# A change to a kernel

A Trainium2 kernel in raw Bass. Each change is traced through the code before it is run; then its result is given, and at the end why.

## The inputs

From the reference program:

~~~python
kernel_name = 'mk_lm_tower_d2_tok_ids256_r4_8cbc64'
~~~

The reference program's inputs, by name, type and shape:

~~~text
x: int32 [1, 2048]
L0_tok_leaf_ids: int32 [2048, 8]
L0_tok_op_ids: int32 [2048, 7]
L0_tok_comp_emb: float32 [256, 64]
L0_tok_op_emb: float32 [64, 64]
L0_tok_W_bin: float32 [192, 64]
L0_tok_b_bin: float32 [64]
L0_tok_gamma: float32 [64]
L0_tok_beta: float32 [64]
L0_attn_Wq: float32 [4, 64, 64]
L0_attn_Wk: float32 [4, 64, 64]
L0_attn_Wv: float32 [4, 64, 64]
L0_attn_Wo: float32 [4, 64, 64]
L0_attn_bo: float32 [4, 64]
L0_attn_g1: float32 [4, 64]
L0_attn_b1: float32 [4, 64]
L0_attn_W1: float32 [4, 64, 256]
L0_attn_bf1: float32 [4, 256]
L0_attn_W2: float32 [4, 256, 64]
L0_attn_bf2: float32 [4, 64]
L0_attn_g2: float32 [4, 64]
L0_attn_b2: float32 [4, 64]
L0_ffn_ln_w: float32 [64]
L0_ffn_ln_b: float32 [64]
L0_ffn_W: float32 [64, 64]
L0_ffn_b: float32 [64]
L1_attn_w_qkv: float32 [64, 192]
L1_attn_w_proj: float32 [64, 64]
L1_attn_b_proj: float32 [64]
L1_attn_slopes: float32 [8]
L1_ffn_gamma: float32 [64]
L1_ffn_beta: float32 [64]
L1_ffn_Wr: float32 [64, 8]
L1_ffn_br: float32 [8]
L1_ffn_W1: float32 [8, 64, 128]
L1_ffn_b1: float32 [8, 128]
L1_ffn_W2: float32 [8, 128, 64]
L1_ffn_b2: float32 [8, 64]
~~~

## The kernel

This version passes the check below. Parts that the changes do not touch are left out, as marked.

~~~python
from contextlib import ExitStack
import concourse.bass as bass
from concourse import mybir
import numpy as np
P = 128
D = 64
S = 2048
HALVES = 2
COLS = S // HALVES
CH = 512
NCH = COLS // CH
NB = COLS // P
NG = 4
GC = COLS // NG
NT = S // P
HEADS = 8
DH = D // HEADS
LAYERS = 4
FF = 256
ITERS = 30
E = 8
HID = 128
LEAVES = 8
SLOTS = 16
EPS = 1e-5
NORM_GAIN = 100.0
HOT_BUFS = 4
# ... lines 28 to 31 left out
ALU = mybir.AluOpType
ACT = mybir.ActivationFunctionType
AX = mybir.AxisListType
WEIGHTS = [
# ... lines 36 to 43 left out
CONSTS = [
# ... lines 45 to 48 left out
LAYER_A = [("wqv", 2 * P), ("wk", P), ("wo", D), ("g1", 1), ("b1", 1), ("bo", 1)]
LAYER_B = [("w1", HALVES * FF), ("w2", 2 * D), ("bf1", 2), ("bf2", 1), ("g2", 1), ("b2", 1)]
def offsets(table):
    out, at = {}, 0
    for name, width in table:
        out[name] = (at, width)
        at += width
    return out, at
W_AT, W_N = offsets(WEIGHTS)
C_AT, C_N = offsets(CONSTS)
A_AT, A_N = offsets(LAYER_A)
B_AT, B_N = offsets(LAYER_B)
LATE = W_AT["dec_q"][0]
def build(nc, token_idx, id_table, weights, consts, layer_a, layer_b, out):
    ctx = ExitStack()
    with ctx:
        def sb(name, shape, dt=F32):
            return ctx.enter_context(nc.sbuf_tensor(name, shape, dt))
        def sem(name):
            return ctx.enter_context(nc.semaphore(name))
# ... lines 69 to 72 left out
        def W(name):
            at, n = W_AT[name]
            return wt[:, at:at + n]
        def C(name):
            at, n = C_AT[name]
            return ct[:, at:at + n]
        def A(name):
            at, n = A_AT[name]
            return la[:, at:at + n]
        def B(name):
            at, n = B_AT[name]
            return lb[:, at:at + n]
        def big(name):
            return sb(name, [P, COLS])
        def chunk(t, c):
            return t[:, c * CH:(c + 1) * CH]
        def group(t, g):
            return t[:, g * GC:(g + 1) * GC]
        ps = ctx.enter_context(nc.psum_tensor("ps", [P, 8, CH], F32))
        idx = sb("idx", [P, NT], I32)
# ... lines 93 to 118 left out
        def view(k, inner=None):
            t = space[:, k, :]
            return t if inner is None else t.rearrange("p (n w) -> p n w", w=inner)
# ... lines 122 to 136 left out
        q_max = sb("q_max", [P, NT, HEADS])
        q_sh = view(3, D)
        q_e = view(4, D)
        q_sum = sb("q_sum", [P, NT, HEADS])
        q_inv = sb("q_inv", [P, NT, HEADS])
        q_n = view(5, D)
        q_T = view(6)
        k_part = sb("k_part", [P, 2])
        k_own = sb("k_own", [P, 1])
        k_neg = sb("k_neg", [P, 1])
        k_sums = sb("k_sums", [P, 2])
        k_half = sb("k_half", [P, 1])
        k_inv = sb("k_inv", [P, 1])
        ctx_T = sb("ctx_T", [P, D])
        mix = sb("mix", [P, P])
        act_h = sb("act_h", [P, 4, CH])
        f_state = view(0)
        f_tanh = view(1)
        f_mid = view(2)
        f_gate = view(4)
        f_wt = sb("f_wt", [P, P])
        f_w = sb("f_w", [P, 2 * P])
        f_sumsq = sb("f_sumsq", [P, NG, 4])
        f_rstd_sb = sb("f_rstd_sb", [P, NG, 4])
        minus_half = sb("minus_half", [P, 4])
        f_squares = sb("f_squares", [P, NT, D + 1])
        f_tok = view(5)
        f_c = sb("f_c", [P, 1])
        f_c_gain = sb("f_c_gain", [P, 1])
        dq = view(0)
        dk = view(1)
        dqd = view(2)
        q_heads = sb("q_heads", [P, 2, HALVES, HEADS, 2 * P])
        kd_tok = view(3, D)
        dv_tok = view(4, D)
        pick_b = sb("pick_b", [P, E * P], BF16)
        slope_neg = sb("slope_neg", [P, 1])
        row_neg = sb("row_neg", [P, D])
        heads_neg = sb("heads_neg", [P, HEADS])
        q_decay = sb("q_decay", [P, P])
        k_decay = sb("k_decay", [P, D])
        block_decay = sb("block_decay", [P, 1])
        decay = sb("decay", [P, HEADS, P])
# ... lines 180 to 246 left out
        q_shifted = sem("q_shifted")
        q_exped = sem("q_exped")
        q_normed = sem("q_normed")
        q_turned = sem("q_turned")
        q_T_ready = sem("q_T_ready")
        k_summed = sem("k_summed")
        k_total = sem("k_total")
        ctx_ready = sem("ctx_ready")
        ctx_masked = sem("ctx_masked")
        mix_ps = sem("mix_ps")
        mix_ready = sem("mix_ready")
        attn_ready = sem("attn_ready")
        up_ready = sem("up_ready")
        gelu_ready = sem("gelu_ready")
        down_ready = sem("down_ready")
        f_state_ready = sem("f_state_ready")
        f_tanh_ready = sem("f_tanh_ready")
        f_mid_ready = sem("f_mid_ready")
        f_gate_ready = sem("f_gate_ready")
        f_squared = sem("f_squared")
        f_rstd = sem("f_rstd")
        f_products = sem("f_products")
        f_summed = sem("f_summed")
        f_scaled = sem("f_scaled")
        f_turned = sem("f_turned")
        pool_order = sem("pool_order")
        d_qk_ps = sem("d_qk_ps")
        d_kv_ps = sem("d_kv_ps")
        d_q_ready = sem("d_q_ready")
        d_k_ready = sem("d_k_ready")
        d_kv_ready = sem("d_kv_ready")
        d_heads_ready = sem("d_heads_ready")
        d_upd_ps = sem("d_upd_ps")
        d_state_ready = sem("d_state_ready")
        d_scores = sem("d_scores")
        d_scored = sem("d_scored")
        d_block_out = sem("d_block_out")
        d_out_sb = sem("d_out_sb")
        d_proj = sem("d_proj")
        logits_ps = sem("logits_ps")
        gap_ready = sem("gap_ready")
        gap_exped = sem("gap_exped")
        share_ready = sem("share_ready")
# ... lines 290 to 300 left out
        class Order:
            def __init__(self, eng, s):
                self.eng, self.s, self.n, self.loop = eng, s, 0, None
            def did(self, ins):
                ins.then_inc(self.s, 1)
                self.n += 1
            def wait(self):
                n = self.n
                if self.loop is not None:
                    i, base, per = self.loop
                    n = i * per + n
                self.eng.wait_ge(self.s, n)
            def enter(self, i, per):
                self.loop = (i, self.n, per)
            def leave(self, count):
                _, base, per = self.loop
                assert self.n - base == per, self.n - base
                self.n = base + per * count
                self.loop = None
        UNITS = [(1, k, c) for k in range(4) for c in range(NCH)] \
            + [(2, k, c) for k in range(2) for c in range(NCH)] + [(3, 0, c) for c in range(NCH)]
        OP_SLOT = {1: LEAVES, 2: LEAVES + 4, 3: LEAVES + 6}
        KEEP_SLOT = SLOTS - 1
        LEAF_STEPS = [(n, half) for n, u in enumerate(UNITS) if u[0] == 1 for half in range(HALVES)]
        UPPER = [(n, half) for n, u in enumerate(UNITS) if u[0] > 1 for half in range(HALVES)]
        STEPS = len(LEAF_STEPS) + len(UPPER) // 3
        UPPER_FROM = len(LEAF_STEPS) // HALVES
        def sources(step):
            if step < len(LEAF_STEPS):
                n, half = LEAF_STEPS[step]
                _, k, c = UNITS[n]
                return [(slot, half, c) for slot in (2 * k, 2 * k + 1, OP_SLOT[1] + k)]
            q = 3 * (step - len(LEAF_STEPS))
            return [(OP_SLOT[UNITS[n][0]] + UNITS[n][1], half, UNITS[n][2]) for n, half in UPPER[q:q + 3]]
        def steps_for(n):
            return HALVES * (n + 1) if n < UPPER_FROM else len(LEAF_STEPS) + (HALVES * (n - UPPER_FROM) + 1) // 3 + 1
        def hot_row(n, half, row):
            if n < UPPER_FROM:
                return onehot[:, (HALVES * n + half) % HOT_BUFS, row, :]
            return upper_hot[:, HALVES * (n - UPPER_FROM) + half, :]
        def bank(n):
            return ps[:, n, :]
        SUM_BANKS = 3
        def sum_bank(n):
            return bank((3, 4, 7)[n % SUM_BANKS])
        def runs(s, back, ending, t):
            return back > t if ending else not (isinstance(s, int) and s < back)
        block = ctx.enter_context(nc.Block())
        @block.sync
        def _(sp):
            sp.dma_start(idx[:, :], token_idx).then_inc(idx_in, 16)
            sp.dma_start(wt[:, 0:LATE], weights[:, 0:LATE]).then_inc(weights_in, 16)
            sp.dma_start(la[:, :], layer_a[0]).then_inc(layer_a_in, 16)
            sp.dma_start(lb[:, :], layer_b[0]).then_inc(layer_b_in, 16)
            sp.dma_start(wt[:, LATE:W_N], weights[:, LATE:W_N]).then_inc(late_weights_in, 16)
            for i in range(1, LAYERS):
                sp.wait_ge(attn_ready, i * NCH)
                sp.wait_ge(ln_in, i * 2 * NCH + NCH)
                sp.dma_start(la[:, :], layer_a[i]).then_inc(layer_a_in, 16)
                sp.wait_ge(down_ready, i * 8)
                sp.wait_ge(ln_in, i * 2 * NCH + 2 * NCH)
                sp.dma_start(lb[:, :], layer_b[i]).then_inc(layer_b_in, 16)
            sp.wait_ge(final_tok, NCH)
            for half in range(HALVES):
                sp.dma_start(out[0, half * COLS:(half + 1) * COLS, :].rearrange("(j p) d -> p j d", p=P),
                             out_tok[:, :, half * D:(half + 1) * D]).then_inc(stored, 16)
            sp.wait_ge(stored, 16 * HALVES)
        @block.gpsimd
        def _(pool):
# ... lines 370 to 383 left out
            with pool.Fori(0, ITERS) as i:
                for g in range(NG):
                    pool.wait_ge(f_summed, i * NG + (g + 1))
                    nc.gpsimd.tensor_tensor(f_rstd_sb[:, g, :], f_sumsq[:, g, :], minus_half[:, :], ALU.pow).then_inc(f_rstd, 1)
        @block.tensor
        def _(pe):
            def mm(o, l, r, start=True, stop=True, **kw):
                return nc.tensor.matmul(o, l, r, start=start, stop=stop, **kw)
            pe.wait_ge(weights_in, 16)
            pe.wait_ge(consts_in, 16)
            for k, name in enumerate(("wo_T", "wl_T", "wr_T")):
                mm(bank(0)[:, k * P:(k + 1) * P], W(name), C("center"))
            mm(bank(1)[:, 0:1], C("center"), W("tok_b")).then_inc(pe_prep, 1)
            pe.wait_ge(vec_prep, 1)
            for k in range(2):
# ... lines 399 to 408 left out
            for j in range(NB):
                t = ps[:, 3, :].bitcast(BF16)[0:HALVES * SLOTS, j * P:(j + 1) * P]
                last = nc.tensor.transpose(t, ids_b[:, 2 * j:2 * j + 2, :].rearrange("p h s -> p (h s)"), ident_b[:, :])
            last.then_inc(pe_prep, 1)
            pe.wait_ge(act_prep, 2)
            def spread(g):
                if g >= 1:
                    pe.wait_ge(ids_wide_sb, g)
                for b, (slot, half, c) in enumerate(sources(g)):
                    last = mm(bank(b), ident_b[:, half * SLOTS + slot:half * SLOTS + slot + 1].broadcast_to([P, P]), chunk(ids_T, c))
                last.then_inc(ids_wide_ps, 1)
            def passes(n):
                level = UNITS[n][0]
                out = []
                if level == 1:
                    out = [(part[:, v, side * D:(side + 1) * D], 2 * side + v)
                           for part in (leaf_hi, leaf_mid, leaf_lo) for side in range(2) for v in range(2)]
                return out + [(op_hm[:, :], 4), (op_lo[:, :], 4)]
            def gather(n, some, ending):
                for q, (part, row) in enumerate(some):
                    for half in range(HALVES):
                        last = mm(sum_bank(n)[half * D:(half + 1) * D, :], part, hot_row(n, half, row),
                                  UNITS[n][0] == 1 and not ending and q == 0, ending and q == len(some) - 1,
                                  skip_group_check=True)
                        if ending and q == len(some) - 1:
                            last.then_inc(rows_summed, 1)
            def variance(n):
                pe.wait_ge(tree_sq, n + 1)
                mm(bank(5 + n % 2), C("mean"), squares[:, (n % 2) * CH:(n % 2 + 1) * CH]).then_inc(tree_var, 1)
# ... lines 438 to 464 left out
            def centre(n, c):
                pe.wait_ge(ln_in, n * NCH + (c + 1))
                mm(bank(c), C("center"), chunk(x, c)).then_inc(ln_centered, 1)
            def mean_square(n, c):
                pe.wait_ge(ln_squared, n * NCH + (c + 1))
                mm(bank(2 + c), C("mean"), chunk(squares, c)).then_inc(ln_var, 1)
            def ln(n):
                for c in range(NCH):
                    centre(n, c)
                for c in range(NCH):
                    mean_square(n, c)
            ln(0)
            ln(1)
            with pe.Fori(0, LAYERS) as i:
                pe.wait_ge(layer_a_in, i * 16 + 16)
                for c in range(NCH):
                    pe.wait_ge(hn_ready, i * 2 * NCH + (c + 1))
                    mm(bank(c), A("wk"), chunk(hn, c)).then_inc(k_ready, 1)
                    for j in range(4 * c, 4 * c + 4):
                        last = mm(ps[:, 4 + j // 2, (j % 2) * 2 * P:(j % 2 + 1) * 2 * P], hn[:, j * P:(j + 1) * P], A("wqv"))
                        if j % 2 == 1:
                            last.then_inc(qv_ready, 1)
# ... lines 487 to 489 left out
                for c in range(NCH):
                    pe.wait_ge(k_exped, i * NCH + (c + 1))
                    for j in range(4 * c, 4 * c + 4):
                        last = nc.tensor.transpose(ps[:, 2 + c, (j % 4) * P:(j % 4 + 1) * P],
                                                   k_exp[:, j * P:(j + 1) * P], C("ident"))
                    last.then_inc(k_turned, 1)
                def turn_queries(c):
                    pe.wait_ge(q_normed, i * NCH + (c + 1))
                    for j in range(4 * c, 4 * c + 4):
                        last = nc.tensor.transpose(ps[:, 4 + c, (j % 4) * P:(j % 4 + 1) * P],
                                                   q_n[:, 2 * j:2 * j + 2, :].rearrange("p h d -> p (h d)"), C("ident"))
                    last.then_inc(q_turned, 1)
                for c in range(NCH):
                    pe.wait_ge(v_tok_ready, i * 4 + (2 * c + 2))
                    pe.wait_ge(k_tok_ready, i * NCH + (c + 1))
                    for n in range(8 * c, 8 * c + 8):
                        j, half = n // 2, n % 2
                        last = mm(ps[half * D:(half + 1) * D, 0, 0:D], v_tok[:, n, :], k_tok[:, j, half * D:(half + 1) * D],
                                  j == 0, j == NB - 1)
                        if n == NT - 2:
# ... lines 510 to 515 left out
                pe.wait_ge(ctx_masked, i + 1)
                mm(ps[0:D, 2, 0:D], ctx_T[:, :], A("wo"))
                mm(ps[D:P, 2, 0:D], ctx_T[:, :], A("wo")).then_inc(mix_ps, 1)
                turn_queries(1)
                pe.wait_ge(mix_ready, i + 1)
# ... lines 521 to 526 left out
                def up(u):
                    c, half, m = ups[u]
                    if u % 4 == 0:
                        pe.wait_ge(hn_ready, i * 2 * NCH + (NCH + c + 1))
                    if u >= 4:
                        pe.wait_ge(gelu_ready, i * len(ups) + (u - 3))
                    mm(bank(4 + u % 4), B("w1")[:, (half * 2 + m) * P:(half * 2 + m + 1) * P], chunk(hn, c)).then_inc(up_ready, 1)
                def down_pair(u):
                    pe.wait_ge(gelu_ready, i * len(ups) + (u + 2))
                    for v in (u, u + 1):
                        c, half, m = ups[v]
                        last = mm(ps[half * D:(half + 1) * D, c, :], B("w2")[:, m * D:(m + 1) * D], act_h[:, v % 4, :],
                                  m == 0, m == 1)
                        last.then_inc(down_ready, 1)
                for u in (0, 2, 4, 6):
                    up(u)
                    up(u + 1)
                    if u == 4:
                        down_pair(0)
                        down_pair(2)
                centre(i * 2 + 3, 0)
                down_pair(4)
                down_pair(6)
                mean_square(i * 2 + 3, 0)
                centre(i * 2 + 3, 1)
                mean_square(i * 2 + 3, 1)
            N9 = 1 + 2 * LAYERS
            for g in range(NG):
                pe.wait_ge(f_state_ready, g // 2 + 1)
                mm(bank(4 + g)[:, 0:GC], C("ident"), group(f_state, g)).then_inc(f_turned, 1)
            def slot(s, t, ending=False):
                if runs(s, 3, ending, t):
                    g = (t - 3) % NG
                    pe.wait_ge(f_scaled, s - 2)
                    for k in range(2):
                        j = 2 * g + k
                        last = nc.tensor.transpose(bank(4 + g)[:, k * P:(k + 1) * P], f_tok[:, j * P:(j + 1) * P], C("ident"))
                    last.then_inc(f_turned, 1)
                if not ending:
                    pe.wait_ge(f_gate_ready, s + 1)
                    for k in range(2):
                        j = 2 * t + k
                        last = mm(bank(t)[:, k * 2 * P:(k + 1) * 2 * P], f_gate[:, j * P:(j + 1) * P], f_w[:, :])
                    last.then_inc(f_products, 1)
            for t in range(NG):
                slot(t, t)
            with pe.Fori(1, ITERS) as i:
                for t in range(NG):
                    slot(i * NG + t, t)
            for t in range(3):
                slot(ITERS * NG + t, t, True)
            ln(N9 + 1)
            pe.wait_ge(late_weights_in, 16)
            for c in range(NCH):
                pe.wait_ge(hn_ready, 2 * LAYERS * NCH + (c + 1))
                mm(bank(c), W("dec_q"), chunk(hn, c)).then_inc(d_qk_ps, 1)
                for j in range(4 * c, 4 * c + 4):
                    last = mm(ps[:, 4 + j // 2, (j % 2) * 2 * P:(j % 2 + 1) * 2 * P], hn[:, j * P:(j + 1) * P], W("dec_kv"))
                    if j % 2 == 1:
                        last.then_inc(d_kv_ps, 1)
            for c in range(NCH):
                mm(bank(2 + c), W("dec_k"), chunk(hn, c)).then_inc(d_qk_ps, 1)
            pe.wait_ge(d_kv_ready, 4)
            for n in range(NT):
                mm(ps[0:D, 4 + n // 8, (n % 8) * D:(n % 8 + 1) * D], kd_tok[:, n, :], dv_tok[:, n, :])
                last = mm(ps[D:P, 4 + n // 8, (n % 8) * D:(n % 8 + 1) * D], kd_tok[:, n, :], dv_tok[:, n, :])
            last.then_inc(d_upd_ps, 1)
            score_units = [(j, g, half) for j in range(NB) for g in range(2) for half in range(HALVES)]
            def score(u):
                j, g, half = score_units[u]
                quarter = j // 2
                if u % 8 < 4:
                    pe.wait_ge(d_heads_ready, quarter * HALVES * HEADS + (u % 8 + 1) * 4)
                if u >= 4:
                    pe.wait_ge(d_scored, u - 3)
                rhs = q_heads[:, quarter % 2, half, 4 * g:4 * g + 4, (j % 2) * P:(j % 2 + 1) * P]
                mm(bank(u % 4), dk[:, j * P:(j + 1) * P], rhs).then_inc(d_scores, 1)
            def spend_pair(u):
                j, g, _ = score_units[u]
                o = [ps[half * D:(half + 1) * D, 6 + j // 4, (j % 4) * P:(j % 4 + 1) * P] for half in range(HALVES)]
                pe.wait_ge(d_scored, u + 2)
                for h in range(4):
# ... lines 609 to 638 left out
            def up(u):
                e, c, half = units[u]
                if u >= 4:
                    pe.wait_ge(m_gelu, u - 3)
                mm(bank(u % 4), W("moe_w1")[:, (half * E + e) * P:(half * E + e + 1) * P], chunk(xn, c)).then_inc(m_up, 1)
# ... lines 644 to 647 left out
            for j in range(NB):
                last = nc.tensor.transpose(ps[:, 5, :].bitcast(BF16)[0:3 * 2 * E, j * P:(j + 1) * P],
                                           share_parts[:, j, :, :].rearrange("p k e -> p (k e)"), ident_b[:, :])
            last.then_inc(share_turned, 1)
# ... lines 652 to 673 left out
        def _(act):
            order = Order(act, act_order)
            A_ = nc.scalar.activation
# ... lines 677 to 682 left out
            order.wait()
            A_(tab_rstd[:, :], tab_rstd[:, :], ACT.Exp, scale=-0.5).then_inc(act_prep, 1)
            act.wait_ge(pe_prep, 4)
            act.wait_ge(vec_prep, 3)
            A_(ids_T[0:HALVES * SLOTS, :], ps[:, 3, :].bitcast(BF16)[0:HALVES * SLOTS, :], ACT.Copy).then_inc(act_prep, 1)
            def widen(g):
                act.wait_ge(ids_wide_ps, g + 1)
                if g >= 2:
                    act.wait_ge(onehot_ready, g - 1)
                A_(ids_wide[:, g % 2, :, :], ps[:, 0:3, :], ACT.Copy).then_inc(ids_wide_sb, 1)
            def root_mean(n):
                act.wait_ge(rows_summed, HALVES * (n + 1))
                if n >= 2:
                    act.wait_ge(tree_var, n - 1)
                sq = squares[:, (n % 2) * CH:(n % 2 + 1) * CH]
                A_(sq, sum_bank(n), ACT.Square, bias=tree_bias[:, 0:1]).then_inc(tree_sq, 1)
            def root_rest(n):
                lg = logs[:, (n % 2) * CH:(n % 2 + 1) * CH]
                act.wait_ge(tree_var, n + 1)
                order.did(A_(lg, bank(5 + n % 2), ACT.Ln, bias=eps_col[:, 0:1]))
                if n >= 2:
                    act.wait_ge(tree_node, n - 1)
                order.wait()
                A_(rstd[:, (n % 2) * CH:(n % 2 + 1) * CH], lg, ACT.Exp, scale=-0.5).then_inc(tree_rstd, 1)
            decays = [(decay[:, h, :], C("diff"), heads_neg[:, h:h + 1]) for h in range(HEADS)] \
                + [(q_decay[:, :], C("pos_row"), slope_neg[:, 0:1]), (k_decay[:, :], row_neg[:, :], C("pos_left")),
# ... lines 709 to 711 left out
            for n in range(len(UNITS)):
# ... lines 713 to 719 left out
                if n == 5:
                    act.wait_ge(slopes_ready, 3)
                for dst, src, scale in decays[2 * (n - 5):2 * (n - 4)] if n >= 5 else []:
                    A_(dst, src, ACT.Exp, scale=scale).then_inc(act_prep, 1)
            root_rest(len(UNITS) - 1)
            def ln_square(n, c):
                act.wait_ge(ln_centered, n * NCH + (c + 1))
                A_(chunk(squares, c), bank(c), ACT.Square).then_inc(ln_squared, 1)
            def ln_root(n, c):
                act.wait_ge(ln_var, n * NCH + (c + 1))
                order.did(A_(chunk(logs, c), bank(2 + c), ACT.Ln, bias=eps_col[:, 0:1]))
                order.wait()
                A_(chunk(rstd, c), chunk(logs, c), ACT.Exp, scale=-0.5).then_inc(ln_rstd, 1)
            def ln(n):
                for c in range(NCH):
                    ln_square(n, c)
                for c in range(NCH):
                    ln_root(n, c)
            ln(0)
            ln(1)
            with act.Fori(0, LAYERS) as i:
                order.enter(i, 2 * NCH)
                act.wait_ge(k_negmax, i + 1)
                for c in range(NCH):
                    A_(chunk(k_exp, c), bank(c), ACT.Exp, bias=k_neg[:, 0:1],
                       accum_out=k_sums[:, c:c + 1]).then_inc(k_exped, 1)
                for c in range(NCH):
                    for b in range(2 * c, 2 * c + 2):
                        act.wait_ge(q_shifted, i * 4 + (b + 1))
                        A_(v_tok[:, 4 * b:4 * b + 4, :], bank(4 + b).rearrange("p (n w) -> p n w", n=4)[:, :, D:2 * D],
                           ACT.Copy).then_inc(v_tok_ready, 1)
                    A_(q_e[:, 8 * c:8 * c + 8, :], q_sh[:, 8 * c:8 * c + 8, :], ACT.Exp).then_inc(q_exped, 1)
                for c in range(NCH):
                    act.wait_ge(k_turned, i * NCH + (c + 1))
                    A_(k_tok[:, 4 * c:4 * c + 4, :], bank(2 + c).rearrange("p (j w) -> p j w", j=4),
                       ACT.Copy).then_inc(k_tok_ready, 1)
                for c in range(NCH):
                    act.wait_ge(q_turned, i * NCH + (c + 1))
                    A_(chunk(q_T, c), bank(4 + c), ACT.Copy).then_inc(q_T_ready, 1)
                ln(i * 2 + 2)
                act.wait_ge(layer_b_in, i * 16 + 16)
                for u in range(8):
                    act.wait_ge(up_ready, i * 8 + (u + 1))
                    if u == 4:
                        act.wait_ge(down_ready, i * 8 + 4)
                    m = u // 2 % 2
                    A_(act_h[:, u % 4, :], bank(4 + u % 4), ACT.Gelu, bias=B("bf1")[:, m:m + 1]).then_inc(gelu_ready, 1)
                nc.scalar.preload_act_table_set(log_exp)
                for c in range(NCH):
                    ln_square(i * 2 + 3, c)
                    ln_root(i * 2 + 3, c)
            order.leave(LAYERS)
            nc.scalar.preload_act_table(ACT.Silu)
            def slot(s, t, ending=False):
                if not ending:
                    act.wait_ge(f_turned, s + 1)
                    A_(group(f_tanh, t), bank(4 + t)[:, 0:GC], ACT.Tanh, bias=f_c[:, 0:1], scale=1.0 / NORM_GAIN).then_inc(f_tanh_ready, 1)
                    act.wait_ge(f_mid_ready, s + 1)
                    A_(group(f_gate, t), group(f_mid, t), ACT.Silu, scale=1.0 / NORM_GAIN).then_inc(f_gate_ready, 1)
                if runs(s, 1, ending, t):
                    g = (t - 1) % NG
                    act.wait_ge(f_products, s)
                    A_(f_squares[:, 4 * g:4 * g + 4, 0:D].rearrange("p (j h) d -> p j h d", h=HALVES),
                       bank(g).rearrange("p (j w) -> p j w", w=2 * P)[:, :, P:2 * P].rearrange("p j (h d) -> p j h d", h=HALVES),
                       ACT.Square).then_inc(f_squared, 1)
            for t in range(NG):
                slot(t, t)
            with act.Fori(1, ITERS) as i:
                for t in range(NG):
                    slot(i * NG + t, t)
            for t in range(3):
                slot(ITERS * NG + t, t, True)
            nc.scalar.preload_act_table_set(log_exp)
            ln(2 + 2 * LAYERS)
            for c in range(NCH):
                act.wait_ge(d_qk_ps, c + 1)
                A_(chunk(dq, c), bank(c), ACT.Copy, scale=DH ** -0.5).then_inc(d_q_ready, 1)
            for c in range(NCH):
                act.wait_ge(d_qk_ps, NCH + c + 1)
                A_(chunk(dk, c), bank(2 + c), ACT.Copy).then_inc(d_k_ready, 1)
            act.wait_ge(d_q_ready, NCH)
            for quarter in range(NB // 2):
                if quarter >= 2:
                    act.wait_ge(d_scores, (quarter - 1) * 8)
                for g, half in ((0, 0), (0, 1), (1, 0), (1, 1)):
                    for h in range(4 * g, 4 * g + 4):
                        m = half * HEADS + h
                        A_(q_heads[:, quarter % 2, half, h, :], dq[:, quarter * 2 * P:(quarter + 1) * 2 * P], ACT.Copy,
                           scale=C("head_mask")[:, m:m + 1]).then_inc(d_heads_ready, 1)
            for c in range(NCH):
                act.wait_ge(d_stated, (c + 1) * NB)
                A_(chunk(d_out, c), bank(6 + c), ACT.Copy).then_inc(d_out_sb, 1)
            ln(3 + 2 * LAYERS)
            ln(4 + 2 * LAYERS)
            act.wait_ge(gap_ready, 1)
            A_(gap_e[:, :], gap[:, :], ACT.Exp).then_inc(gap_exped, 1)
            for u in range(E * NCH * HALVES):
                e, v = u // (NCH * HALVES), u // HALVES
                act.wait_ge(m_up, u + 1)
                if u >= 4 and u % 2 == 0:
                    act.wait_ge(m_down, v - 1)
                A_(act_h[:, u % 4, :], bank(u % 4), ACT.Gelu, bias=W("moe_b1")[:, e:e + 1]).then_inc(m_gelu, 1)
                if u % 2 == 1:
                    act.wait_ge(share_w_ps, v + 1)
                    if v >= 2:
                        act.wait_ge(m_added, v - 1)
                    A_(share_w[:, v % 2, :], bank(6 + v % 2), ACT.Copy).then_inc(share_w_ready, 1)
            for c in range(NCH):
                act.wait_ge(final_turned, c + 1)
                A_(out_tok[:, 4 * c:4 * c + 4, :], bank(c).rearrange("p (j w) -> p j w", j=4), ACT.Copy).then_inc(final_tok, 1)
        @block.vector
        def _(dve):
            order = Order(dve, vec_order)
            V = nc.vector
            def TT(o, a, b, op):
                return V.tensor_tensor(o, a, b, op)
            def TS(o, a, s1, s2, op0, op1):
                return V.tensor_scalar(o, a, s1, s2, op0, op1)
            def STT(o, a, s, b, op0, op1):
                return V.scalar_tensor_tensor(out=o, in0=a, scalar=s, in1=b, op0=op0, op1=op1)
# ... lines 840 to 848 left out
            for k in range(2):
                order.did(TS(comp_n[:, k, :], comp[:, k, :], mv[:, k, 0:1], tab_rstd[:, k:k + 1], ALU.subtract, ALU.mult))
            order.wait()
            for k in range(2):
# ... lines 853 to 866 left out
            order.wait()
            order.did(V.tensor_copy(keep_b[:, 0:D], ident_b[:, KEEP_SLOT:KEEP_SLOT + 1].broadcast_to([P, D])))
            V.tensor_copy(keep_b[:, D:P], ident_b[:, SLOTS + KEEP_SLOT:SLOTS + KEEP_SLOT + 1].broadcast_to([P, D])).then_inc(vec_prep, 1)
            dve.wait_ge(pe_prep, 3)
            leaf = bank(4)[:, 0:2 * P].rearrange("p (k n) -> p k n", k=2)
# ... lines 872 to 888 left out
            order.wait()
            TS(f_wt[:, :], W("ffn_wT"), W("ffn_ln_w"), None, ALU.mult, ALU.bypass).then_inc(vec_prep, 1)
            dve.wait_ge(ids_in, 16 * NT)
            order.did(V.tensor_copy(ids_b[:, :, :], ids[:, :, :]))
            order.wait()
            TS(ids_b[:, :, KEEP_SLOT], idx[:, :], 1.0, None, ALU.is_gt, ALU.bypass).then_inc(vec_prep, 1)
            def compare(g):
                dve.wait_ge(ids_wide_sb, g + 1)
# ... lines 897 to 899 left out
                if g < len(LEAF_STEPS):
                    hot = onehot[:, g % HOT_BUFS, :, :]
                    for side in range(2):
                        for v in range(2):
                            TS(hot[:, 2 * side + v, :], wide_ids[:, side, :], C("vocab")[:, v:v + 1], None,
                               ALU.is_equal, ALU.bypass)
                    TS(hot[:, 4, :], wide_ids[:, 2, :], C("vocab")[:, 2:3], None, ALU.is_equal, ALU.bypass).then_inc(onehot_ready, 1)
                else:
                    q = 3 * (g - len(LEAF_STEPS))
                    TS(upper_hot[:, q:q + 3, :], wide_ids, C("vocab")[:, 2:3], None, ALU.is_equal, ALU.bypass).then_inc(onehot_ready, 1)
            def normal(n):
                level, k, c = UNITS[n]
                dve.wait_ge(tree_rstd, n + 1)
                o = chunk(norm_tmp, n % 2)
                r = chunk(rstd, n % 2)
                order.did(STT(o, sum_bank(n), tree_bias[:, 0:1], r, ALU.add, ALU.mult))
                order.wait()
                dst = node1[k] if level == 1 else node2[k] if level == 2 else hres
                TS(chunk(dst, c), o, W("tok_gamma"), W("tok_beta"), ALU.mult, ALU.add).then_inc(tree_node, 1)
            for g in range(HALVES):
                compare(g)
            for n in range(len(UNITS)):
                if 2 * n + 2 < STEPS:
                    compare(2 * n + 2)
                if n >= 1:
                    normal(n - 1)
                if 2 * n + 3 < STEPS:
                    compare(2 * n + 3)
                if n == 4:
                    dve.wait_ge(late_weights_in, 16)
                    TS(slope_neg[:, :], W("slope_col"), -1.0, None, ALU.mult, ALU.bypass).then_inc(slopes_ready, 1)
                    TS(row_neg[:, :], W("slope_row"), -1.0, None, ALU.mult, ALU.bypass).then_inc(slopes_ready, 1)
                    TS(heads_neg[:, :], W("slope_heads"), -1.0, None, ALU.mult, ALU.bypass).then_inc(slopes_ready, 1)
                    V.tensor_copy(pick_b[:, :], C("pick_expert")).then_inc(slopes_ready, 1)
            normal(len(UNITS) - 1)
            dve.wait_ge(tree_node, len(UNITS))
            for c in range(NCH):
                dve.wait_ge(pe_prep, 5 + c)
                order.did(TT(chunk(hres, c), chunk(hres, c), bank(c), ALU.mult))
            order.wait()
            for c in range(NCH):
                V.tensor_copy(chunk(x, c), chunk(hres, c)).then_inc(ln_in, 1)
            dve.wait_ge(pe_prep, 7)
            dve.wait_ge(late_weights_in, 16)
            order.did(V.tensor_copy(f_w[:, P:2 * P], C("center")))
            order.did(TS(f_w[:, 0:P], bank(7)[:, 0:P], NORM_GAIN * D ** 0.5, None, ALU.mult, ALU.bypass))
            order.did(TT(f_c[:, :], bank(7)[:, P:P + 1], W("ffn_b"), ALU.add))
            order.wait()
            TS(f_c_gain[:, :], f_c[:, :], NORM_GAIN, None, ALU.mult, ALU.bypass).then_inc(vec_prep, 1)
            def ln(n, c, dst, inc, gamma=None, beta=None, plus=None, post=None):
                dve.wait_ge(ln_rstd, n * NCH + (c + 1))
                if gamma is None and plus is None:
                    TT(chunk(dst, c), bank(c), chunk(rstd, c), ALU.mult).then_inc(inc, 1)
                    return
                order.did(TT(chunk(norm_tmp, c), bank(c), chunk(rstd, c), ALU.mult))
                order.wait()
                if plus is not None:
                    TT(chunk(dst, c), chunk(norm_tmp, c), chunk(plus, c), ALU.add).then_inc(inc, 1)
                else:
                    TS(chunk(dst, c), chunk(norm_tmp, c), gamma, beta, ALU.mult, ALU.add).then_inc(inc, 1)
            for c in range(NCH):
                ln(0, c, x, ln_in, plus=C("pe"))
            def residual(c, src):
                order.did(TT(chunk(hres, c), chunk(hres, c), src, ALU.add))
                order.wait()
                V.tensor_copy(chunk(x, c), chunk(hres, c)).then_inc(ln_in, 1)
            def layer(i, last=False):
# ... lines 967 to 974 left out
                for b in range(4):
# ... lines 976 to 978 left out
                    if b == 0:
                        dve.wait_ge(k_swapped, i + 1)
                        dve.wait_ge(k_max, i + 1)
                        TS(k_neg[:, :], bank(2)[:, 0:1], k_own[:, 0:1], -1.0, ALU.max, ALU.mult).then_inc(k_negmax, 1)
                    order.wait()
                    ins = TT(q_sh[:, 4 * b:4 * b + 4, :].rearrange("p n (h d) -> p n h d", h=HEADS), q,
                             q_max[:, 4 * b:4 * b + 4, :].unsqueeze(3).broadcast_to([P, 4, HEADS, DH]), ALU.subtract)
                    ins.then_inc(q_shifted, 1)
                for c in range(NCH):
# ... lines 988 to 993 left out
                    TT(q_n[:, t, :].rearrange("p n (h d) -> p n h d", h=HEADS),
                       q_e[:, t, :].rearrange("p n (h d) -> p n h d", h=HEADS),
                       q_inv[:, t, :].unsqueeze(3).broadcast_to([P, 8, HEADS, DH]), ALU.mult).then_inc(q_normed, 1)
                dve.wait_ge(k_exped, i * NCH + NCH)
                TT(k_half[:, :], k_sums[:, 0:1], k_sums[:, 1:2], ALU.add).then_inc(k_summed, 1)
                dve.wait_ge(ctx_ready, i * 2 + 2)
                dve.wait_ge(pool_zeroed, 2)
                TT(ctx_T[:, :], ps[:, 0, 0:D], C("head_block"), ALU.mult).then_inc(ctx_masked, 1)
                dve.wait_ge(k_total, i + 1)
                order.did(V.reciprocal(k_inv[:, :], bank(1)[:, 0:1]))
                order.wait()
                dve.wait_ge(mix_ps, i + 1)
                order.did(TS(mix[0:D, 0:D], ps[0:D, 2, 0:D], k_inv[0:D, 0:1], DH ** -0.5, ALU.mult, ALU.mult))
                order.wait()
                TS(mix[D:P, D:P], ps[D:P, 2, 0:D], k_inv[D:P, 0:1], DH ** -0.5, ALU.mult, ALU.mult).then_inc(mix_ready, 1)
                for c in range(NCH):
                    dve.wait_ge(attn_ready, i * NCH + (c + 1))
# ... lines 1011 to 1016 left out
                    dve.wait_ge(ln_in, (i * 2 + 3) * NCH)
                    layer_out = STT(chunk(x, c), bank(c), B("bf2"), chunk(x, c), ALU.add, ALU.add)
                    if last:
                        order.did(layer_out)
                        order.wait()
                        residual(c, chunk(x, c))
                    else:
                        layer_out.then_inc(ln_in, 1)
            with dve.Fori(0, LAYERS - 1) as i:
                order.enter(i, 16)
                layer(i)
            order.leave(LAYERS - 1)
            layer(LAYERS - 1, True)
            N9 = 1 + 2 * LAYERS
            dve.wait_ge(pool_order, 2)
            for c in range(NCH):
                dve.wait_ge(ln_rstd, N9 * NCH + (c + 1))
                order.did(TT(chunk(norm_tmp, c), bank(c), chunk(rstd, c), ALU.mult))
                order.wait()
                TS(chunk(f_state, c), chunk(norm_tmp, c), NORM_GAIN, f_c_gain[:, 0:1], ALU.mult, ALU.subtract).then_inc(f_state_ready, 1)
            def slot(s, t, ending=False):
                if not ending:
                    dve.wait_ge(f_tanh_ready, s + 1)
                    STT(group(f_mid, t), bank(4 + t)[:, 0:GC], f_c_gain[:, 0:1], group(f_tanh, t), ALU.add, ALU.add).then_inc(f_mid_ready, 1)
                if runs(s, 3, ending, t):
                    g = (t - 3) % NG
                    dve.wait_ge(f_rstd, s - 2)
                    TT(group(f_tok, g).rearrange("p (j h d) -> p j h d", j=2, h=HALVES),
                       bank(g).rearrange("p (j w) -> p j w", w=2 * P)[:, :, 0:P].rearrange("p j (h d) -> p j h d", h=HALVES),
                       f_rstd_sb[:, g, :].rearrange("p (j h) -> p j h", j=2).unsqueeze(3).broadcast_to([P, 2, HALVES, D]), ALU.mult).then_inc(f_scaled, 1)
                if runs(s, 1, ending, t):
                    g = (t - 1) % NG
                    dve.wait_ge(f_squared, s)
                    V.tensor_reduce(f_sumsq[:, g, :], f_squares[:, 4 * g:4 * g + 4, :], AX.X, ALU.add).then_inc(f_summed, 1)
            for t in range(NG):
                slot(t, t)
            with dve.Fori(1, ITERS) as i:
                for t in range(NG):
                    slot(i * NG + t, t)
            for t in range(3):
                slot(ITERS * NG + t, t, True)
            for c in range(NCH):
                dve.wait_ge(f_turned, ITERS * NG + 2 * c + 2)
                for g in (2 * c, 2 * c + 1):
                    order.did(TS(group(norm_tmp, g), bank(4 + g)[:, 0:GC], 1.0 / NORM_GAIN, f_c[:, 0:1], ALU.mult, ALU.add))
                order.wait()
                residual(c, chunk(norm_tmp, c))
            for c in range(NCH):
                ln(N9 + 1, c, hn, hn_ready)
            dve.wait_ge(act_prep, 13)
            for b in range(4):
                dve.wait_ge(d_kv_ps, b + 1)
                kv = bank(4 + b).rearrange("p (n w) -> p n w", n=4)
                order.did(TT(kd_tok[:, 4 * b:4 * b + 4, :], kv[:, :, 0:D],
                             k_decay[:, :].unsqueeze(1).broadcast_to([P, 4, D]), ALU.mult))
                V.tensor_copy(dv_tok[:, 4 * b:4 * b + 4, :], kv[:, :, D:2 * D]).then_inc(d_kv_ready, 1)
            dve.wait_ge(pool_zeroed, 3)
# ... lines 1074 to 1079 left out
            order.did(TT(dqd[:, :].rearrange("p (j t) -> p j t", j=NB), dq[:, :].rearrange("p (j t) -> p j t", j=NB),
                         q_decay[:, :].unsqueeze(1).broadcast_to([P, NB, P]), ALU.mult))
            dve.wait_ge(d_upd_ps, 1)
            order.did(TT(updates[:, :, :], ps[:, 4:6, :].rearrange("p b (n d) -> p (b n) d", d=D),
                         C("head_block").unsqueeze(1).broadcast_to([P, NT, D]), ALU.mult))
            order.did(V.memset(state[:, 0, :], 0.0))
            order.wait()
# ... lines 1087 to 1103 left out
            for c in range(NCH):
                dve.wait_ge(d_proj, c + 1)
                order.did(TS(chunk(norm_tmp, c), bank(c), W("dec_b"), None, ALU.add, ALU.bypass))
                order.wait()
                residual(c, chunk(norm_tmp, c))
# ... lines 1109 to 1113 left out
            order.did(TT(logits[:, :, :], bank(4)[:, 0:NT * E].rearrange("p (n e) -> p n e", e=E),
                         W("moe_br")[:, 0:E].unsqueeze(1).broadcast_to([P, NT, E]), ALU.add))
            order.wait()
            for n in range(NT):
# ... lines 1118 to 1151 left out
            dve.wait_ge(share_T_ready, 1)
            V.tensor_copy(share_T[0:3 * 2 * E, :], ps[:, 5, :].bitcast(BF16)[0:3 * 2 * E, :]).then_inc(share_T_ready, 1)
            for v in range(E * NCH):
                e, c = v // 2, v % 2
# ... lines 1156 to 1162 left out
def pack(table, columns, n):
    at, width = offsets(table)
    out = np.zeros(n + (P, width), np.float32)
    for name, (a, w) in at.items():
        v = np.asarray(columns[name])
        out[..., a:a + w] = v
    return out
def twice(v):
    return np.concatenate([v, v]).reshape(P, 1)
def diagonal(*blocks):
    a, b = blocks
    out = np.zeros(a.shape[:-2] + (P, a.shape[-1] + b.shape[-1]), np.float32)
    out[..., :D, :a.shape[-1]] = a
    out[..., D:, a.shape[-1]:] = b
    return out
# ... lines 1178 to 1205 left out
def kernel(**inputs):
# ... lines 1207 to 1244 left out
    def column(v):
        return np.concatenate([v, v], 1)[:, :, None]
# ... lines 1247 to 1265 left out
    args = [nc.dram_tensor(name, v.shape, mybir.dt.from_np(v.dtype), kind="ExternalInput").ap() for name, v in arrays.items()]
    out = nc.dram_tensor("out", (1, S, D), F32, kind="ExternalOutput").ap()
# ... lines 1268 to 1271 left out
~~~

## The check

Each version is built for the chip and then run in the instruction-level simulator with its race detector on. The run must end, and the outputs must be finite and agree with the reference within bounds. A version can fail by a data race, a semaphore race, a deadlock, NaN or inf, wrong values, a read of memory that it has not written, or a refusal by the build. The simulator fills memory that was never written with NaN and refuses most reads of bytes that still belong to an earlier tile. The race detector takes semaphore waits and drains, with what follows from them, as order. Queue order serves between TensorE's matmuls and transposes, except in the row-tile case below; on another engine it does not order a compute instruction's write after an earlier compute instruction's read, whatever the distance. It also counts as data races, when nothing orders them, two engines on one PSUM bank and 32-partition quadrant, reads included; two matmuls from different row tiles of one tiling mode into one bank and quadrant; and two Pool instructions in which different Q7 cores both read or both write the same 16 partitions, the cores being counted from each operand's start partition. A wait on an engine's compute instruction covers its earlier compute instructions. Most reads of SBUF or PSUM bytes last written under another tensor's name are refused, padding included.

## Change 1, to the kernel above

~~~diff
--- before.py
+++ after.py
@@ -155,7 +155,7 @@
         f_mid = view(2)
         f_gate = view(4)
         f_wt = sb("f_wt", [P, P])
-        f_w = sb("f_w", [P, 2 * P])
+        f_w = sb("f_w", [P, P])
         f_sumsq = sb("f_sumsq", [P, NG, 4])
         f_rstd_sb = sb("f_rstd_sb", [P, NG, 4])
         minus_half = sb("minus_half", [P, 4])
@@ -265,7 +265,8 @@
         f_gate_ready = sem("f_gate_ready")
         f_squared = sem("f_squared")
         f_rstd = sem("f_rstd")
-        f_products = sem("f_products")
+        f_centred = sem("f_centred")
+        f_mapped = sem("f_mapped")
         f_summed = sem("f_summed")
         f_scaled = sem("f_scaled")
         f_turned = sem("f_turned")
@@ -343,6 +344,10 @@
         SUM_BANKS = 3
         def sum_bank(n):
             return bank((3, 4, 7)[n % SUM_BANKS])
+        def centred(g):
+            return ps[:, g % 2, g // 2 * GC:(g // 2 + 1) * GC]
+        def mapped(g):
+            return ps[:, 2 + g % 2, g // 2 * GC:(g // 2 + 1) * GC]
         def runs(s, back, ending, t):
             return back > t if ending else not (isinstance(s, int) and s < back)
         block = ctx.enter_context(nc.Block())
@@ -566,8 +571,12 @@
                     pe.wait_ge(f_gate_ready, s + 1)
                     for k in range(2):
                         j = 2 * t + k
-                        last = mm(bank(t)[:, k * 2 * P:(k + 1) * 2 * P], f_gate[:, j * P:(j + 1) * P], f_w[:, :])
-                    last.then_inc(f_products, 1)
+                        last = mm(centred(t)[:, k * P:(k + 1) * P], f_gate[:, j * P:(j + 1) * P], C("center"))
+                    last.then_inc(f_centred, 1)
+                    for k in range(2):
+                        j = 2 * t + k
+                        last = mm(mapped(t)[:, k * P:(k + 1) * P], f_gate[:, j * P:(j + 1) * P], f_w[:, :])
+                    last.then_inc(f_mapped, 1)
             for t in range(NG):
                 slot(t, t)
             with pe.Fori(1, ITERS) as i:
@@ -778,9 +787,9 @@
                     A_(group(f_gate, t), group(f_mid, t), ACT.Silu, scale=1.0 / NORM_GAIN).then_inc(f_gate_ready, 1)
                 if runs(s, 1, ending, t):
                     g = (t - 1) % NG
-                    act.wait_ge(f_products, s)
+                    act.wait_ge(f_centred, s)
                     A_(f_squares[:, 4 * g:4 * g + 4, 0:D].rearrange("p (j h) d -> p j h d", h=HALVES),
-                       bank(g).rearrange("p (j w) -> p j w", w=2 * P)[:, :, P:2 * P].rearrange("p j (h d) -> p j h d", h=HALVES),
+                       centred(g).rearrange("p (j h d) -> p j h d", j=2, h=HALVES),
                        ACT.Square).then_inc(f_squared, 1)
             for t in range(NG):
                 slot(t, t)
@@ -941,8 +950,7 @@
                 V.tensor_copy(chunk(x, c), chunk(hres, c)).then_inc(ln_in, 1)
             dve.wait_ge(pe_prep, 7)
             dve.wait_ge(late_weights_in, 16)
-            order.did(V.tensor_copy(f_w[:, P:2 * P], C("center")))
-            order.did(TS(f_w[:, 0:P], bank(7)[:, 0:P], NORM_GAIN * D ** 0.5, None, ALU.mult, ALU.bypass))
+            order.did(TS(f_w[:, :], bank(7)[:, 0:P], NORM_GAIN * D ** 0.5, None, ALU.mult, ALU.bypass))
             order.did(TT(f_c[:, :], bank(7)[:, P:P + 1], W("ffn_b"), ALU.add))
             order.wait()
             TS(f_c_gain[:, :], f_c[:, :], NORM_GAIN, None, ALU.mult, ALU.bypass).then_inc(vec_prep, 1)
@@ -1041,8 +1049,9 @@
                 if runs(s, 3, ending, t):
                     g = (t - 3) % NG
                     dve.wait_ge(f_rstd, s - 2)
+                    dve.wait_ge(f_mapped, s - 2)
                     TT(group(f_tok, g).rearrange("p (j h d) -> p j h d", j=2, h=HALVES),
-                       bank(g).rearrange("p (j w) -> p j w", w=2 * P)[:, :, 0:P].rearrange("p j (h d) -> p j h d", h=HALVES),
+                       mapped(g).rearrange("p (j h d) -> p j h d", j=2, h=HALVES),
                        f_rstd_sb[:, g, :].rearrange("p (j h) -> p j h", j=2).unsqueeze(3).broadcast_to([P, 2, HALVES, D]), ALU.mult).then_inc(f_scaled, 1)
                 if runs(s, 1, ending, t):
                     g = (t - 1) % NG
~~~

### Trace

1. The hunks in order.
 - `f_w` shrinks from `[P, 2 * P]` to `[P, P]`.
 - Semaphore `f_products` is replaced by `f_centred` and `f_mapped`.
 - New helpers: `centred(g)` is bank `g % 2`, columns `g // 2 * 256` onward, 256 wide; `mapped(g)` is bank `2 + g % 2`, same columns.
 - PE slot: two matmuls into `centred(t)` with `C("center")`, increment `f_centred`; two into `mapped(t)` with `f_w`, increment `f_mapped`.
 - ACT slot: waits `f_centred` at `s`, squares `centred(g)`.
 - DVE preparation: the copy of `center` into `f_w` goes; the scaled map fills all of `f_w`.
 - DVE slot: adds `dve.wait_ge(f_mapped, s - 2)` and reads `mapped(g)`.

2. `f_w`: is every byte written before use? `TS(f_w[:, :], bank(7)[:, 0:P], ...)` writes all 128 columns, and the matmul reads all 128. One `order.did` disappears, but the `Order` count is kept in Python and this code is outside any loop, so later `order.wait()` values follow. `vec_prep` still gets its increment from `f_c_gain`, after `order.wait()` has covered `f_w`. The change does not alter the `vec_prep` count. `C("center")` is already a moving operand in the first matmuls, behind `consts_in`. This hunk is sound.

3. Shapes. `mm(centred(t)[:, k * P:(k + 1) * P], f_gate[:, j * P:(j + 1) * P], C("center"))` has K = 128, M = 128, N = 128. With k = 0, 1 it fills 256 columns. The ACT view `"p (j h d) -> p j h d", j=2, h=2` gives [128, 2, 2, 64], equal to the old view's shape and to the output's. The DVE view of `mapped(g)` has the same shape, matching `f_tok` and the broadcast `f_rstd_sb`. One PSUM input goes to each instruction. Legal and same values.

4. Start flags. Two groups now share a bank, and each matmul has `start=True, stop=True`. The Trainium skill's PSUM page says that the first-matmul flag clears bits over the bank, not data. Nothing here accumulates over several matmuls, so step 2's write into the upper half of bank 0 leaves step 0's data intact.

5. Bank sharing, ACT against PE, in `centred`. Step n uses bank n % 2.
 - ACT squares step s - 1 in slot s. The next PE write to that bank is step s + 1.
 - PE waits `pe.wait_ge(f_gate_ready, s + 1)` with its own step number, so step s + 1 waits for value s + 2, the gate of ACT slot s + 1.
 - That gate is later in ACT's queue than the square of slot s, and a wait on it covers earlier instructions.
 - Example: step 2 writes bank 0 after `f_gate_ready` 3, from ACT slot 2; the square of step 0 is in ACT slot 1. Ordered.
 - Middle trip: step 62 writes bank 0 after gate 63 (slot 62); the square of step 60 is in slot 61. Ordered.
 - In the other direction, the square of step 0 waits `f_centred` 1, whose increment follows step 0's matmuls; the step-2 write is after the square. This side is held by the `f_gate_ready` wait.

6. Bank sharing, DVE against PE, in `mapped`. Step n uses bank 2 + n % 2. DVE reads step s - 3 in slot s, two slots later than ACT's square. Question: is PE's write of step s - 1, in the same bank, ordered with that read?
 - First trip: s = 3. DVE reads `mapped(0)`: bank 2, columns 0 to 255, all four quadrants. PE step 2 writes `mapped(2)`: bank 2, columns 256 to 511.
 - Is the PE write after the DVE read? PE slot 2 has no transpose, since `runs(2, 3, False, 2)` is false, so it waits only `f_gate_ready` 3. That is ACT's gate of slot 2, which waits `f_mid_ready` 3, the DVE `STT` of slot 2. The read is in DVE slot 3, later. No order this way.
 - Is the DVE read after the PE write? DVE slot 3 waits `f_tanh_ready` 4, then `f_rstd` 1 and `f_mapped` 1. `f_mapped` 1 is step 0's increment; step 2's is value 3.
 - `f_tanh_ready` 4 comes from ACT slot 3's Tanh, which waits `f_turned` 4, supplied by the four identity matmuls before any slot. Earlier in ACT's queue is the square of slot 2, waiting `f_centred` 2, which is step 1. That reaches only step 1's centred matmuls.
 - `f_rstd` 1 comes from Pool after `f_summed` 1, which depends on the square of step 0. The later sums that DVE itself issued before slot 3 reach no further than `f_squared` 2, again step 1.
 - So neither direction has an order, and the two engines touch one bank and quadrant.

7. Does the steady loop supply an order that the first trip lacks? Take s = 60: DVE reads step 57, bank 3; PE step 59 writes bank 3.
 - PE slot 59 first waits `f_scaled` 57, which is DVE's scaling in slot 59, of step 56. The read in question gives `f_scaled` 58, which PE waits for only in slot 60.
 - PE's `f_gate_ready` 60 goes back to the DVE `STT` of slot 59, still before slot 60.
 - DVE slot 60 waits `f_tanh_ready` 61, back to `f_turned` 61. The four initial turns plus slots 3 to 59 make 4 + 57 = 61, so this is the transpose of PE slot 59. It is issued before the products of step 59 in that slot, so it covers step 58 at most.
 - `f_mapped` 58 covers step 57. The conflict stands on every trip.

8. End: s = 120, ending. DVE reads step 117 in bank 3, with `f_rstd` 118 and `f_mapped` 118. PE step 119 writes bank 3 and raises `f_mapped` to 120. Again unordered. The old layout put step s - 1 and step s - 3 in different banks of the four; that separation is what the change removes.

9. Remaining places. Semaphore values: `f_centred` and `f_mapped` each rise once per slot from PE only, to 120, and waits are at most 120 and 118; no ambiguity. Deadlock: the added wait is on an increment that PE issues in slot s - 3, so it always arrives. Before the loop, banks 0 to 3 were used by the earlier normalisation; `f_state_ready` through the turns and the gate chain covers its DVE reads and, through `ln_rstd`, ACT's reads. After the loop, `ln(N9 + 1)` begins behind `ln_in`, which comes after DVE's last scaling.

10. Weighing. Values, shapes and hang checks close. The bank conflict between PE's `mapped` write of step n + 2 and DVE's read of `mapped` step n has no ordering chain in either direction from slot 3 on. The PSUM page names TensorE write against VectorE read on one bank and quadrant as a collision even at disjoint columns, and the detector counts it. The forecast is a data race on bank 2 or 3 in the iterated section.

Verdict before the run: it fails with a data race (chance of passing: 4 in 100).

### Result

The version failed with a data race.

~~~text
PsumBankConflict: PSUM bank conflict (core 0): DVE READ(ps) and the earlier PE WRITE(ps) both use PSUM bank 2, partitions 0-31, and nothing orders them: the earlier instruction is PE instruction #671 and engine DVE is only synchronized with PE instructions through #665.
Prior Instruction I-820 :  PE Matmult out=[dt.float32@ps_set+1408:[[4096, 128], [1, 128]]] in=[dt.float32@f_w_set:[[128, 128], [1, 128]], dt.float32@space_set+4736:[[8192, 128], [1, 128]]] start_tensor_calc=True stop_tensor_calc=True tile_size=(128, 128) tile_position=(0, 0)  update:S[f_mapped]++1
Current Instruction I-2584 : DVE TensorTensor wait:S[f_mapped]>=1 out=[dt.float32@space_set+5120:[[8192, 128], [1, 256]]] in=[dt.float32@ps_set+1024:[[4096, 128], [1, 256]], dt.float32@f_rstd_sb_set:[[16, 128], [1, 4], [0, 64]]] op=AluOpType.mult  update:S[f_scaled]++1
~~~

## Trying a fix

Step 6 found it: PE #671 is step 2's second `mapped` matmul (offset 1408, bank 2), DVE I-2584 reads step 0's `mapped` at 1024, and #665 is step 1's last `centred` matmul. The read must wait for the mapping of step s - 1; only 120 exist.

~~~diff
--- before.py
+++ after.py
@@ -1050,5 +1050,5 @@
                     g = (t - 3) % NG
                     dve.wait_ge(f_rstd, s - 2)
-                    dve.wait_ge(f_mapped, s - 2)
+                    dve.wait_ge(f_mapped, s - t if ending else s)
                     TT(group(f_tok, g).rearrange("p (j h d) -> p j h d", j=2, h=HALVES),
                        mapped(g).rearrange("p (j h d) -> p j h d", j=2, h=HALVES),
~~~

Value s covers PE's write of step s - 1. Step s + 1 writes that bank after `f_gate_ready` s + 2, which goes back to DVE's `STT` of slot s + 1, behind the read. PE slot s - 1 needs nothing from DVE slot s, so no cycle forms. The ending slots ask for 120, the full count, where a bare s would ask for 121 and hang. Bank conflicts elsewhere stay ordered; left-out lines are a small risk. Chance of passing: 93 in 100.

The patched version passed the check.

The pass confirms that the added order closes the race and that no hang follows; it shows nothing of a chip, on which the patched version was not run. The patch cures the fault and keeps both halves of the split. It gives up some overlap: DVE's scaling of step s - 3 no longer runs beside PE's mapping of step s - 1. "The read must wait" is too strong: banks that keep the two steps apart would also serve.

## Why change 1 failed

The deciding rule is the checker's bank rule: two engines in one PSUM bank and quadrant need an order, whatever columns they touch. The Trainium skill's PSUM page says a TensorE write against a VectorE read there raises `PSUM_COLLISION` even at disjoint columns, with mostly wrong reads, so a chip run whose accesses overlap is harmed (not run). Before the change, `bank(t)` gave step n + 2 another bank.

The trace in hindsight. Step 6 decided it: it named the bank, the two steps and how far DVE's knowledge of PE reaches, "step 1's centred matmuls", which agrees with the message if only matmuls are counted.

Step 9 is false in "waits are at most 120 and 118". The ending slots run s = 120, 121, 122, so in the failing version `f_mapped` is waited at 118, 119 and 120; its top is 120. The semaphore still reaches 120, so no hang follows. The patched version waits for 120 in all three.

The failing run settles the first-trip pair. The pairs of steps 7 and 8 were not reported; recounted, they are unordered too, and the patched version orders them by the same wait.

To carry over. When a PSUM buffer is re-laid so that its bank is reused after fewer steps, trace for each reader whether each later write to that bank and quadrant by another engine, at any columns, waits for it, or the read waits for that write; a reader that runs several slots late is the one to test.
